# A change to a kernel

A Trainium2 kernel in raw Bass. Each change is traced through the code before it is run; then its result is given, and at the end why.

## The inputs

From the reference program:

~~~python
kernel_name = 'mk_conv_seq_d2_conv_nchw64_dc40f8'
~~~

The reference program's inputs, by name, type and shape:

~~~text
x: float32 [4, 64, 80, 80]
L0_conv_mask: float32 [1, 1, 80, 80]
L1_conv_mask: float32 [1, 1, 80, 80]
~~~

## The kernel

This version passes the check below. Parts that the changes do not touch are left out, as marked.

~~~python
from contextlib import ExitStack
import concourse.bass as bass
from concourse import mybir
F32 = mybir.dt.float32
F16 = mybir.dt.float16
ALU = mybir.AluOpType
ACT = mybir.ActivationFunctionType
AX = mybir.AxisListType
LAYERS, IMAGES, C, SIDE = 2, 4, 64, 80
UNITS = LAYERS * IMAGES
HALF = SIDE // 2
STRIPS, TILES = 3, 14
PITCH = HALF + 2
TW = STRIPS * PITCH
FROWS = TILES + 2
FLEN = FROWS * TW + 4
WRAP = 2 * PITCH
CLEN = TILES * TW + WRAP
GLEN = TW + CLEN
CHUNKS = [(0, 4), (4, 4), (8, 3), (11, 3)]
NK = len(CHUNKS)
ZSCALE = 4096.0
BIG = 1.0e30
FREE = 2
ZFREE = 4
SFREE = 4
EXP_AND_LN = 6
def contextual_attention(nc, x, mask0, mask1, ident, valid, out):
    mid = nc.dram_tensor("mid", (IMAGES, C, SIDE, SIDE), F32, kind="Internal").ap()
    with ExitStack() as ctx:
        def sb(name, shape, dt):
            return ctx.enter_context(nc.sbuf_tensor(name, shape, dt))
        def ps(name, shape):
            return ctx.enter_context(nc.psum_tensor(name, shape, F32))
        def sem(name):
            return ctx.enter_context(nc.semaphore(name))
        G = sb("G", [TW, TILES * GLEN], F32)
        HL = sb("HL", [128, FLEN], F16)
        LH = sb("LH", [128, FLEN], F16)
        H1 = sb("H1", [128, FLEN], F16)
        HV = sb("HV", [128, FLEN], F16)
        XP = sb("XP", [128, TILES * STRIPS, 2 * PITCH], F32)
        Bh = sb("Bh", [TW, TILES * 2 * 128], F16)
        Bl = sb("Bl", [TW, TILES * 2 * 128], F16)
        SQ = sb("SQ", [128, FLEN], F32)
        RB = sb("RB", [TW, TILES * TW], F32)
        BC = sb("BC", [TW, CLEN], F32)
        SH = sb("SH", [TW, SFREE, 4 * TW], F32)
        SHJ = sb("SHJ", [TW, 4 * TW], F32)
        Z = sb("Z", [TW, FREE, 4 * TW], F32)
        Zh = sb("Zh", [TW, ZFREE, 4 * TW], F16)
        Zl = sb("Zl", [TW, ZFREE, 4 * TW], F16)
        BX = sb("BX", [128, FROWS * TW], F32)
        S = BX[0:TW, 0:FREE * 4 * TW].rearrange("p (r n) -> p r n", r=FREE)
        OSB = BX[:, FREE * 4 * TW:].rearrange("p (s w) -> p s w", w=2 * PITCH)
        idn = sb("idn", [128, 128], F32)
        ones = sb("ones", [128, 1], F32)
# ... lines 58 to 62 left out
        nsq = sb("nsq", [TW, TILES], F32)
# ... lines 64 to 68 left out
        R = sb("R", [TW, TILES], F32)
        RA = sb("RA", [TW, UNITS * TILES], F32)
# ... lines 71 to 81 left out
        psM = ps("psM", [128, FREE, 512])
        const_in = sem("const_in")
        cleared = sem("cleared")
# ... lines 85 to 87 left out
        mask_ready = sem("mask_ready")
        x_in = sem("x_in")
        h_inner = sem("h_inner")
        h_made = sem("h_made")
        l_inner = sem("l_inner")
        l_made = sem("l_made")
        f_in = sem("f_in")
        box_step = sem("box_step")
        norm_cols = sem("norm_cols")
        r_step = sem("r_step")
        root_made = sem("root_made")
        r_psum = sem("r_psum")
        r_rows = sem("r_rows")
        blk_psum = sem("blk_psum")
# ... lines 102 to 106 left out
        act_gate = sem("act_gate")
        dve_gate = sem("dve_gate")
        pe_gate = sem("pe_gate")
        sp_gate = sem("sp_gate")
        pool_gate = sem("pool_gate")
        neg_made = sem("neg_made")
        s_read = sem("s_read")
# ... lines 114 to 127 left out
        z_used = sem("z_used")
        o_read = sem("o_read")
        stored = sem("stored")
        NB = NK * TILES
        GROUPS = 4
        PAIRS = TILES // 2
        CLEARED = 10
        BOX_STEPS = 5
        R_STEPS = 7
        LSE_STEPS = 6
        def cols(k, wrap=True):
            s0, n = CHUNKS[k]
            return (s0 + 1) * TW, n * TW + (WRAP if wrap and k == NK - 1 else 0)
        def out_parts(k):
            s0, n = CHUNKS[k]
            for j in range(STRIPS):
                q = [TILES * j + s for s in range(s0, s0 + n + (k == NK - 1)) if s > 0 or j == 0]
                for a in range(2):
                    rows = [r for r in q if 1 - a <= r <= HALF - a]
                    if rows:
                        yield a, j, rows[0] - TILES * j - s0, len(rows), rows[0] - 1 + a
        def pair_of(k, i):
            return (i + PAIRS - 2) % PAIRS if k == NK - 1 else i
        def block_groups(i):
            return [g for g in (2 * i, 2 * i + 1) if g < PAIRS]
        N_OUT = [len(list(out_parts(k))) for k in range(NK)]
        N_X = 6
        N_F = 6
        block = ctx.enter_context(nc.Block())
        @block.sync
        def _(sp):
            sp.dma_start(idn[:, :], ident).then_inc(const_in, 16)
            sp.dma_start(vld[:, :], valid).then_inc(const_in, 16)
            for layer, m in enumerate((mask0, mask1)):
                sp.dma_start(G[layer:layer + 1, 0:SIDE * SIDE],
                             m.rearrange("o c h w -> (o c) (h w)")).then_inc(mask_in, 16)
            def load_image(src):
                for a in range(2):
                    rows = src.rearrange("c (h two) w -> two c h w", two=2)[1 - a]
                    v = XP[64 * a:64 * a + 64, :, :].rearrange("p (t j) w -> p j t w", j=STRIPS)
                    for j in range(STRIPS):
                        lo, hi = max(TILES * j, 1 - a), min(TILES * (j + 1), HALF + 1 - a)
                        h = lo - 1 + a
                        sp.dma_start(v[:, j, lo - TILES * j:hi - TILES * j, 1:1 + SIDE],
                                     rows[:, h:h + hi - lo, :]).then_inc(x_in, 16)
            def lay_out_features(u):
                sp.wait_ge(h_made, 2 * (u + 1))
                sp.wait_ge(l_made, 2 * (u + 1))
                up, n = slice(64, 128), FLEN
                for dst, src in ((HL[0:64, :], LH[up, :]), (LH[0:64, :], HL[up, :]),
                                 (H1[0:64, :], LH[up, :]), (H1[up, 0:n - 1], LH[up, 1:n]),
                                 (HV[0:64, :], LH[up, :]), (HV[up, 0:n - TW], LH[up, TW:n])):
                    sp.dma_start(dst, src).then_inc(f_in, 16)
            def store_chunk(u, k, dst):
                sp.wait_ge(o_read, (u * NK + k + 1) * 2 + 2 * FREE)
                v = OSB[:, :, :].rearrange("p (s j) w -> p j s w", j=STRIPS)
                for a, j, s, n, h in out_parts(k):
                    rows = dst.rearrange("c (h two) w -> two c h w", two=2)[1 - a]
                    sp.dma_start(rows[:, h:h + n, :],
                                 v[64 * a:64 * a + 64, j, s:s + n, 1:1 + SIDE]).then_inc(stored, 16)
            def shift(u, k, t, slot):
                c0, n = cols(k)
                i = (u * NK + k) * TILES + t
                sp.wait_ge(y_made, i + 1)
                sp.wait_ge(y1_made, i + 1)
                sp.dma_start(SH[1:TW, slot, 1:n], G[0:TW - 1, bass.ds(t * GLEN + c0, n - 1)]).then_inc(sh_in[slot], 16)
            def shift_strip(u, k):
                c0, n = cols(k)
                c = u * NK + k
                sp.wait_ge(y1_made, (c + 1) * TILES + SFREE)
                sp.sem_inc(sp_gate, 1)
                sp.wait_ge(z_made, c * TILES + 1)
                above = (TILES - 1) * GLEN + c0 - TW
                sp.dma_start(SHJ[PITCH:TW, 0:n], G[0:TW - PITCH, above:above + n]).then_inc(shj_in, 16)
            def free_image(u):
                sp.wait_ge(h_inner, u + 1)
                sp.wait_ge(l_inner, u + 1)
                sp.wait_ge(box_step, u * BOX_STEPS + 1)
                sp.sem_inc(sp_gate, 1)
                sp.wait_ge(blk_psum, (u + 1) * PAIRS)
            def unit(u, dst, more, image):
                for k in range(NK):
                    with sp.Fori(0, PAIRS // 2) as i:
                        for t in range(4):
                            shift(u, k, 4 * i + t, (2 * k + t) % SFREE)
                    for t in (TILES - 2, TILES - 1):
                        shift(u, k, t, (2 * k + t) % SFREE)
                    if k == 0 and more:
                        lay_out_features(u + 1)
                    if k >= 1:
                        store_chunk(u, k - 1, dst)
                    shift_strip(u, k)
                store_chunk(u, NK - 1, dst)
                if image is not None:
                    free_image(u + 1)
                    sp.wait_ge(stored, (u + 1) * sum(N_OUT) * 16 + 16)
                    load_image(image)
            def one(tensor, b):
                return tensor[bass.ds(b, 1)].rearrange("o c h w -> (o c) h w")
            sp.sem_inc(stored, 16)
            sp.wait_ge(cleared, CLEARED)
            load_image(x[0])
            lay_out_features(0)
# ... lines 231 to 240 left out
            unit(UNITS - 1, out[IMAGES - 1], False, None)
            sp.wait_ge(stored, (UNITS * sum(N_OUT) + 1) * 16)
        @block.tensor
        def _(pe):
            pe.sem_inc(z_used, ZFREE)
            pe.wait_ge(const_in, 32)
            pe.wait_ge(cleared, CLEARED)
            pe.wait_ge(mask_step, 6)
            for t in range(TILES):
                last = pe.matmul(psM[0:TW, 0, 2 * t:2 * t + 2], SQ[0:LAYERS, t * TW:(t + 1) * TW],
                                 idn[0:LAYERS, 0:LAYERS], start=True, stop=True)
            last.then_inc(mask_cols, 1)
            pe.wait_ge(mask_ready, 1)
            def norms(u):
                pe.wait_ge(box_step, (u + 1) * BOX_STEPS)
                pe.wait_ge(lse_rows, u * GROUPS + 1)
                for t in range(TILES):
                    for dy in range(3):
                        last = pe.matmul(psM[0:TW, 0, t:t + 1], BX[64:128, (t + dy) * TW:(t + dy + 1) * TW],
                                         ones[64:128, :], start=(dy == 0), stop=(dy == 2))
                last.then_inc(norm_cols, 1)
            def spread(u, col, made, read, start=0):
                for g in range(GROUPS):
                    if g >= 2:
                        pe.wait_ge(read, u * GROUPS + g - 1 + start)
                    for t in range(4 * g, min(4 * g + 4, TILES)):
                        last = pe.matmul(psM[0:TW, g % 2, (t % 4) * TW:(t % 4 + 1) * TW],
                                         col[:, t:t + 1].to_broadcast([TW, TW]), idn[0:TW, 0:TW],
                                         start=True, stop=True)
                    last.then_inc(made, 1)
            def block_group(u, g):
                if g == 0:
                    pe.wait_ge(r_rows, (u + 1) * GROUPS)
                if g >= 2:
                    pe.wait_ge(blk_l, u * PAIRS + g - 1)
                for t in (2 * g, 2 * g + 1):
                    for b in range(2):
                        xt = XP[:, t * STRIPS:(t + 1) * STRIPS, :].rearrange("p r w -> p (r w)")[:, b:2 * TW:2]
                        o = (t % 2 * 2 + b) * 128
                        last = pe.transpose(psM[0:TW, g % 2, o:o + 128], xt, idn[:, :])
                last.then_inc(blk_psum, 1)
            TERMS = [(HL, LH, dy, dx) for dy in range(3) for dx in range(3)]
            TERMS += [(H1, H1, dy, 0) for dy in range(3)]
            TERMS += [(HV, HV, 0, 2), (HL, HL, 2, 2)]
            def score_tile(u, k, t, par, at):
                s0, w = CHUNKS[k]
                stored = 0
                if isinstance(t, int):
                    first = s0 if s0 % 2 == 0 else s0 - 1
                    stored = w if t < s0 else max(0, t // 2 * 2 - s0) if t < s0 + w else 0
                    if stored and (t == first + 2 or (k == NK - 1 and at == 0)):
                        pe.wait_ge(g_read, (u * NK + k) * TILES + at + FREE)
                pe.wait_ge(g_read, (u * NK + k) * TILES + at + 1)
                for i in range(stored):
# ... lines 295 to 297 left out
                for i, (st, mv, dy, dx) in enumerate(TERMS if n else ()):
                    lo = (s0 + stored + dy) * TW + dx
                    last = pe.matmul(psG[0:TW, par, stored * TW:w * TW], st[:, bass.ds((t + dy) * TW + dx, TW)],
                                     mv[:, lo:lo + n], start=(i == 0), stop=(i == len(TERMS) - 1))
                last.then_inc(g_ready, 1)
            def paste_tile(u, k, t, par, order, first=False, end=False):
                n = cols(k)[1]
                z = (u * NK + k) * TILES + order
                pe.wait_ge(zl_made, z + 1 + FREE)
                for b in range(2):
                    for i, (w, m) in enumerate(((Bh, Zh), (Bl, Zh), (Bh, Zl))):
                        last = pe.matmul(psO[:, k % 2, b, 0:n],
                                         w[:, bass.ds((2 * t + b) * 128, 128)], m[:, par, 0:n],
                                         start=first and i == 0, stop=end and i == 2)
                last.then_inc(z_used, 1)
            def step(u, z, v, b, more=True):
                if z is not None:
                    pe.wait_ge(o_read, (u * NK + z + 1) * 2)
                def pair(i, odd):
                    first, end = isinstance(i, int) and i == 0, isinstance(i, int) and i == PAIRS - 1
                    if b is not None:
                        for par in range(FREE):
                            score_tile(v, b, 2 * pair_of(b, i) + par, par, 2 * i + par)
                    if z is not None:
                        slot = 2 * ((z + odd) % 2)
                        paste_tile(u, z, 2 * i + 1, slot, 2 * i, first=first)
                        paste_tile(u, z, 0 if end else 2 * i + 2, slot + 1, 2 * i + 1, end=end)
                    if z is None and b == NK - 1:
                        for g in block_groups(i):
                            block_group(v, g)
                lone = 2 if b is None else min(PAIRS - 1, (sum(CHUNKS[b]) + 3) // 4 * 2)
                for i in range(lone):
                    pair(i, i % 2)
                if lone < PAIRS - 1:
                    with pe.Fori(lone // 2, PAIRS // 2) as i:
                        pair(2 * i, 0)
                        pair(2 * i + 1, 1)
                if z == 0 and more:
                    scales(v)
                pair(PAIRS - 1, 0)
            def scales(v):
                pe.wait_ge(r_step, (v + 1) * R_STEPS)
                spread(v, R, r_psum, r_rows)
            def log_sums(v):
                pe.wait_ge(lse_dve, (v + 1) * LSE_STEPS)
                pe.wait_ge(blk_l, (v + 1) * PAIRS)
                spread(v, lse, lse_psum, lse_rows, 1)
            def unit(u, more):
                if more:
                    norms(u + 1)
                for k in range(NK + 1 if more else NK):
                    if k == 1 and more:
                        pe.wait_ge(f_in, (u + 2) * N_F * 16)
                    step(u, k if k < NK else None, u + 1, k - 1 if k >= 1 and more else None, more)
                if more:
                    log_sums(u + 1)
            norms(0)
            scales(0)
            pe.wait_ge(f_in, N_F * 16)
            for k in range(NK):
                step(0, None, 0, k)
# ... lines 359 to 363 left out
        def _(act):
# ... lines 365 to 371 left out
            def high_features(u):
                act.wait_ge(x_in, (u + 1) * N_X * 16)
                if not (isinstance(u, int) and u == 0):
                    act.wait_ge(f_in, u * N_F * 16)
                    act.wait_ge(g_ready, u * NB)
                act.activation(LH[64:128, TW:TW * (TILES + 1)].rearrange("p (r w) -> p r w", w=PITCH)[:, :, 1:1 + HALF],
                               XP[64:128, :, 1:1 + SIDE:2], ACT.Copy).then_inc(h_inner, 1)
                act.wait_ge(h_inner, u + 1)
                act.activation(LH[64:128, PITCH:TW], LH[64:128, TILES * TW:TILES * TW + 2 * PITCH],
                               ACT.Copy).then_inc(h_made, 1)
                act.activation(LH[64:128, (TILES + 1) * TW:(TILES + 1) * TW + 2 * PITCH], LH[64:128, TW + PITCH:2 * TW],
                               ACT.Copy).then_inc(h_made, 1)
            def read_rows(u, g, rows, made, read):
                act.wait_ge(made, u * GROUPS + g + 1)
                n = min(4, TILES - 4 * g) * TW
                act.activation(rows[:, 4 * g * TW:4 * g * TW + n], psM[0:TW, g % 2, 0:n], ACT.Copy).then_inc(read, 1)
            def high_blocks(u, g):
                if g == 0:
                    act.wait_ge(z_used, u * NB + ZFREE)
                act.wait_ge(blk_psum, u * PAIRS + g + 1)
                act.activation(Bh[:, g * 512:(g + 1) * 512], psM[0:TW, g % 2, :], ACT.Copy).then_inc(blk_h, 1)
            def score_pair(u, k, j):
                c0, n = cols(k, False)
                c = (u * NK + k) * TILES
                for par in range(FREE if k < NK - 1 else 0):
                    t = 2 * j + par
                    act.wait_ge(max_made, c + t + 1)
                    if par == 0 and not (isinstance(u, int) and u == 0):
                        act.wait_ge(z_made, c + t + 1 - NB + TILES + 2)
                    act.activation(G[:, bass.ds(t * GLEN + c0, n)], psG[0:TW, par, 0:n], ACT.Copy).then_inc(g_read, 1)
                act.wait_ge(neg_made, (u * NK + k) * PAIRS + j + 1)
                for par in range(FREE):
# ... lines 404 to 408 left out
                    for m, e in enumerate(parts):
                        last = act.activation(e, e, ACT.Exp, bias=nm[:, bass.ds(k * TILES + t, 1)],
                                              accum_out=sg[:, bass.ds((k + m) * TILES + t, 1)])
                    last.then_inc(s_read, 1)
            def softmax_tile(u, k, t):
                c0, n = cols(k)
                i = (u * NK + k) * TILES + t
                act.wait_ge(arg_made, i + 2)
                act.sem_inc(act_gate, 1)
                y = G[:, bass.ds(t * GLEN + c0, n)]
                act.activation(y, y, ACT.Exp, bias=nb[:, bass.ds(u * TILES + t, 1)]).then_inc(y_made, 1)
            def high_pair(u, k, i, odd):
                n = cols(k)[1]
                z = (u * NK + k) * TILES + 2 * i
                slot = 2 * ((k + odd) % 2)
                act.wait_ge(z_used, z + 2)
                for j in range(2):
                    act.wait_ge(z_made, z + j + 2)
                    act.activation(Zh[:, slot + j, 0:n], Z[:, j, 0:n], ACT.Copy, scale=ZSCALE).then_inc(zh_made, 1)
            def read_out(u, k):
                c = u * NK + k
                n = cols(k)[1]
                act.wait_ge(z_used, (c + 1) * TILES + ZFREE)
                act.wait_ge(stored, (u * sum(N_OUT) + sum(N_OUT[:k]) + 1) * 16)
                for b in range(2):
                    act.activation(OSB[:, 0:n // PITCH, b:b + 2 * HALF + 1:2],
                                   psO[:, k % 2, b, 0:n].rearrange("p (s w) -> p s w", w=PITCH)[:, :, 0:HALF + 1],
                                   ACT.Copy, scale=0.25 / ZSCALE).then_inc(o_read, 1)
            def step(u, z, v, b, more=True):
                if z is None:
                    if b < NK - 1:
                        with act.Fori(0, PAIRS) as i:
                            score_pair(v, b, i)
                        return
                    for i in range(PAIRS):
                        score_pair(v, b, i)
                        for g in block_groups(i):
                            high_blocks(v, g)
                    return
                def pair(i, odd):
                    end = isinstance(i, int) and i == PAIRS - 1
                    if not end:
                        high_pair(u, z, i + 1, odd + 1)
                    elif z + 1 < NK:
                        high_pair(u, z + 1, 0, 0)
                    if z + 1 < NK:
                        softmax_tile(u, z + 1, 2 * i)
                        softmax_tile(u, z + 1, 2 * i + 1)
                    if b is not None:
                        score_pair(v, b, i)
                with act.Fori(0, PAIRS // 2 - 1) as i:
                    pair(2 * i, 0)
                    pair(2 * i + 1, 1)
                if z == 0 and more:
                    scales(v)
                pair(PAIRS - 3, 0)
                pair(PAIRS - 2, 1)
                if z == 0 and more:
                    for g in range(GROUPS):
                        read_rows(v, g, RB, r_psum, r_rows)
                pair(PAIRS - 1, 0)
                read_out(u, z)
            def scales(v):
                act.wait_ge(r_step, v * R_STEPS + 1)
                act.activation(lnn[:, :], nsq[:, :], ACT.Ln).then_inc(root_made, 1)
                act.wait_ge(root_made, 2 * v + 1)
                act.activation(root[:, :], lnn[:, :], ACT.Exp, scale=0.5).then_inc(root_made, 1)
            def log_sums(v):
                act.wait_ge(lse_dve, v * LSE_STEPS + 2)
                act.activation(ed[:, :], df[:, :], ACT.Exp).then_inc(lse_act, 1)
                act.wait_ge(lse_dve, v * LSE_STEPS + 4)
                act.activation(lns[:, :], tot[:, :], ACT.Ln).then_inc(lse_act, 1)
            def unit(u, more):
                for t in range(TILES):
                    if t % 2 == 0 and t // 2 < GROUPS:
                        read_rows(u, t // 2, BC, lse_psum, lse_rows)
                    if t == 2 * GROUPS:
                        act.wait_ge(lse_rows, (u + 1) * GROUPS + 1)
                        act.activation(BC[:, TILES * TW:CLEN], BC[:, PITCH:TW], ACT.Copy).then_inc(lse_wrap, 1)
                    if t == TILES - 4 and more:
                        high_features(u + 1)
                    softmax_tile(u, 0, t)
                high_pair(u, 0, 0, 0)
                for k in range(NK + 1 if more else NK):
                    step(u, k if k < NK else None, u + 1, k - 1 if k >= 1 and more else None, more)
                if more:
                    log_sums(u + 1)
            act.wait_ge(cleared, CLEARED)
            high_features(0)
            scales(0)
            for g in range(GROUPS):
                read_rows(0, g, RB, r_psum, r_rows)
            for k in range(NK):
                step(0, None, 0, k)
            log_sums(0)
            with act.Fori(0, UNITS - 1) as u:
                unit(u, True)
            unit(UNITS - 1, False)
        def box_sums(eng, p0, p1, step, base):
            wide, tall = (TILES + 2) * TW, TILES * TW
            sq, bx = SQ[p0:p1, :], BX[p0:p1, :]
            eng.tensor_tensor(bx[:, 0:wide], sq[:, 0:wide], sq[:, 1:wide + 1], ALU.add).then_inc(step, 1)
            eng.wait_ge(step, base + 1)
            eng.tensor_tensor(bx[:, 0:wide], bx[:, 0:wide], sq[:, 2:wide + 2], ALU.add).then_inc(step, 1)
            eng.wait_ge(step, base + 2)
            eng.tensor_tensor(sq[:, 0:tall], bx[:, 0:tall], bx[:, TW:TW + tall], ALU.add).then_inc(step, 1)
            eng.wait_ge(step, base + 3)
            eng.tensor_tensor(sq[:, 0:tall], sq[:, 0:tall], bx[:, 2 * TW:2 * TW + tall], ALU.add).then_inc(step, 1)
        @block.vector
        def _(dve):
            for tile, value in ((XP[:, :, :], 0.0), (HL[:, :].bitcast(F32), 0.0), (LH[:, :].bitcast(F32), 0.0),
                                (H1[:, :].bitcast(F32), 0.0), (HV[:, :].bitcast(F32), 0.0), (ones[:, :], 1.0),
                                (SH[:, :, :], 0.0), (SHJ[:, :], 0.0)):
                dve.memset(tile, value).then_inc(cleared, 1)
            dve.sem_inc(zl_made, FREE)
            dve.sem_inc(arg_made, 1)
            dve.sem_inc(z_made, 1)
            dve.memset(SQ[0:LAYERS, :], 0.0).then_inc(mask_step, 1)
            dve.wait_ge(mask_in, 32)
            dve.wait_ge(mask_step, 1)
            m = G[0:LAYERS, 0:SIDE * SIDE].rearrange("p (h w) -> p h w", w=SIDE)
            f = SQ[0:LAYERS, 0:FROWS * TW].rearrange("p (r j w) -> p j r w", j=STRIPS, w=PITCH)
            for j in range(STRIPS):
                lo, hi = max(TILES * j - 1, 0), min(TILES * j + TILES + 1, HALF)
                r = lo - (TILES * j - 1)
                last = dve.tensor_copy(f[:, j, r:r + hi - lo, 1:1 + HALF], m[:, 2 * lo:2 * hi:2, 0:SIDE:2])
            last.then_inc(mask_step, 1)
            dve.wait_ge(mask_step, 2)
            box_sums(dve, 0, LAYERS, mask_step, 2)
            dve.memset(G[:, :].rearrange("p (t c) -> p t c", c=GLEN)[:, :, 0:TW], 0.0)
            dve.wait_ge(mask_cols, 1)
            dve.wait_ge(const_in, 32)
            dve.tensor_scalar(mmc[:, :, :], psM[0:TW, 0, 0:LAYERS * TILES].rearrange("p (t l) -> p l t", l=LAYERS),
                              0.0, None, ALU.is_equal).then_inc(mask_ready, 1)
            dve.wait_ge(mask_ready, 1)
            for layer in range(LAYERS):
                last = dve.tensor_tensor(mmc[:, layer, :], mmc[:, layer, :], vld[:, :], ALU.mult)
            last.then_inc(mask_ready, 1)
            dve.wait_ge(mask_ready, 2)
            for u in range(UNITS):
                at = slice(u * TILES, (u + 1) * TILES)
                dve.tensor_scalar(mm20[:, at], mmc[:, u // IMAGES, :], 20.0, None, ALU.mult).then_inc(mask_ready, 1)
                dve.tensor_scalar(nb[:, at], mmc[:, u // IMAGES, :], -1.0, BIG, ALU.add, ALU.mult).then_inc(mask_ready, 1)
            dve.tensor_scalar(big[:, :], vld[:, :], -2.0 * BIG, BIG, ALU.mult, ALU.add).then_inc(mask_ready, 1)
            dve.wait_ge(mask_ready, 2 + 2 * UNITS + 1)
            def low_features(u):
                dve.wait_ge(h_inner, u + 1)
                inner = lambda a: a[64:128, TW:TW * (TILES + 1)].rearrange("p (r w) -> p r w", w=PITCH)[:, :, 1:1 + HALF]
                dve.tensor_tensor(inner(HL), XP[64:128, :, 1:1 + SIDE:2], inner(LH), ALU.subtract).then_inc(l_inner, 1)
                dve.wait_ge(l_inner, u + 1)
                dve.tensor_copy(HL[64:128, PITCH:TW], HL[64:128, TILES * TW:TILES * TW + 2 * PITCH]).then_inc(l_made, 1)
                dve.tensor_copy(HL[64:128, (TILES + 1) * TW:(TILES + 1) * TW + 2 * PITCH],
                                HL[64:128, TW + PITCH:2 * TW]).then_inc(l_made, 1)
            def squared_norms(u):
                dve.wait_ge(norm_cols, u + 1)
                dve.tensor_scalar(nsq[:, :], psM[0:TW, 0, 0:TILES], 1e-8, None, ALU.max).then_inc(r_step, 1)
            def scales(u):
                at = u * R_STEPS
                dve.wait_ge(root_made, 2 * (u + 1))
                dve.reciprocal(rcp[:, :], root[:, :]).then_inc(r_step, 1)
                dve.wait_ge(r_step, at + 2)
                dve.tensor_tensor(quo[:, :], nsq[:, :], rcp[:, :], ALU.mult).then_inc(r_step, 1)
                dve.wait_ge(r_step, at + 3)
                dve.tensor_tensor(nrm2[:, :], quo[:, :], root[:, :], ALU.add).then_inc(r_step, 1)
                dve.wait_ge(r_step, at + 4)
                dve.reciprocal(rcp[:, :], nrm2[:, :]).then_inc(r_step, 1)
                dve.wait_ge(r_step, at + 5)
                mm = mm20[:, bass.ds(u * TILES, TILES)]
                dve.tensor_tensor(R[:, :], rcp[:, :], mm, ALU.mult).then_inc(r_step, 1)
                dve.tensor_tensor(RA[:, bass.ds(u * TILES, TILES)], rcp[:, :], mm, ALU.mult).then_inc(r_step, 1)
            def low_blocks(u, g):
                dve.wait_ge(blk_h, u * PAIRS + g + 1)
                at = slice(g * 512, (g + 1) * 512)
                dve.tensor_tensor(Bl[:, at], psM[0:TW, g % 2, :], Bh[:, at], ALU.subtract).then_inc(blk_l, 1)
            def score_pair(u, k, j):
                s0, w = CHUNKS[k]
                n = w * TW
                c = (u * NK + k) * TILES
                for par in range(FREE):
                    dve.wait_ge(g_ready, c + 2 * j + par + 1)
                    dve.wait_ge(s_read, c + 2 * j + par + 1)
                    dve.sem_inc(dve_gate, 1)
                    dve.tensor_tensor_reduce(S[:, par, 0:n], psG[0:TW, par, 0:n], RB[:, s0 * TW:s0 * TW + n], 1.0, 0.0,
                                             ALU.mult, ALU.max, mx[:, par:par + 1]).then_inc(max_made, 1)
                dve.wait_ge(max_made, c + 2 * j + 2)
                dve.tensor_scalar(nm[:, bass.ds(k * TILES + 2 * pair_of(k, j), 2)], mx[:, :], -1.0, None, ALU.mult).then_inc(neg_made, 1)
                if k == NK - 1:
                    for par in range(FREE):
                        at = (2 * pair_of(k, j) + par) * GLEN + cols(k)[0]
                        dve.tensor_copy(G[:, bass.ds(at, n)], psG[0:TW, par, 0:n]).then_inc(g_read, 1)
            def log_sums(u):
                at = u * LSE_STEPS
                by_tile = lambda a: a.rearrange("p (k t) -> p t k", t=TILES)
                dve.wait_ge(s_read, (u + 1) * NB + FREE)
                last = slice((NK - 1) * TILES, NK * TILES)
                dve.tensor_reduce(nM[:, :], by_tile(nm[:, :]), AX.X, ALU.min).then_inc(lse_dve, 1)
                dve.tensor_tensor(sg[:, last], sg[:, last], sg[:, NK * TILES:], ALU.add)
                dve.wait_ge(lse_dve, at + 1)
                dve.tensor_tensor(df[:, :].rearrange("p (k t) -> p k t", t=TILES),
                                  nM[:, :].unsqueeze(1).to_broadcast([TW, NK, TILES]),
                                  nm[:, :].rearrange("p (k t) -> p k t", t=TILES), ALU.subtract).then_inc(lse_dve, 1)
                dve.wait_ge(lse_act, u * 2 + 1)
                dve.tensor_tensor(df[:, :], ed[:, :], sg[:, 0:NK * TILES], ALU.mult).then_inc(lse_dve, 1)
                dve.wait_ge(lse_dve, at + 3)
                dve.tensor_reduce(tot[:, :], by_tile(df[:, :]), AX.X, ALU.add).then_inc(lse_dve, 1)
                dve.wait_ge(lse_act, u * 2 + 2)
                dve.tensor_tensor(tot[:, :], lns[:, :], nM[:, :], ALU.subtract).then_inc(lse_dve, 1)
                dve.wait_ge(lse_dve, at + 5)
                dve.tensor_tensor(lse[:, :], tot[:, :], big[:, :], ALU.max).then_inc(lse_dve, 1)
            def argument(u, k, t):
                c0, n = cols(k)
                g = G[:, bass.ds(t * GLEN + c0, n)]
                dve.scalar_tensor_tensor(out=g, in0=g, scalar=RA[:, bass.ds(u * TILES + t, 1)], in1=BC[:, c0 - TW:c0 - TW + n],
                                         op0=ALU.mult, op1=ALU.subtract).then_inc(arg_made, 1)
            def sum_pair(u, k, i):
                c0, n = cols(k)
                c = u * NK + k
                end = isinstance(i, int) and i == PAIRS - 1
                dve.wait_ge(y1_made, c * TILES + (TILES if end else 2 * i + 3) + SFREE)
                dve.wait_ge(zh_made, c * TILES + 2 * i + FREE)
                dve.wait_ge(zl_made, c * TILES + 2 * i + FREE)
                for j in range(2):
                    t = 0 if end and j == 1 else 2 * i + 1 + j
                    if end and j == 1:
                        dve.wait_ge(shj_in, (c + 1) * 16)
                        above = SHJ[:, 0:n]
                    else:
                        above = G[:, bass.ds((t - 1) * GLEN + c0 - TW, n)]
                    dve.tensor_tensor(Z[:, j, 0:n], G[:, bass.ds(t * GLEN + c0, n)], above, ALU.add).then_inc(z_made, 1)
            def low_pair(u, k, i, odd):
                n = cols(k)[1]
                slot = 2 * ((k + odd) % 2)
                for j in range(2):
                    dve.wait_ge(zh_made, (u * NK + k) * TILES + 2 * i + j + 1 + FREE)
                    dve.scalar_tensor_tensor(out=Zl[:, slot + j, 0:n], in0=Z[:, j, 0:n], scalar=ZSCALE,
                                             in1=Zh[:, slot + j, 0:n], op0=ALU.mult, op1=ALU.subtract).then_inc(zl_made, 1)
            def step(u, z, v, b, more=True):
                if z is None:
                    if b < NK - 1:
                        with dve.Fori(0, PAIRS) as i:
                            score_pair(v, b, i)
                        return
                    for i in range(PAIRS):
                        score_pair(v, b, i)
                        for g in block_groups(i):
                            low_blocks(v, g)
                    return
                def pair(i, odd):
                    end = isinstance(i, int) and i == PAIRS - 1
                    low_pair(u, z, i, odd)
                    if isinstance(i, int):
                        if not end:
                            sum_pair(u, z, i + 1)
                        elif z + 1 < NK:
                            sum_pair(u, z + 1, 0)
                    else:
                        sum_pair(u, z, i + 1)
                    if z + 1 < NK:
                        argument(u, z + 1, 2 * i)
                        argument(u, z + 1, 2 * i + 1)
                    if b is not None:
                        score_pair(v, b, i)
                with dve.Fori(0, PAIRS // 2 - 1) as i:
                    pair(2 * i, 0)
                    pair(2 * i + 1, 1)
                if z == 0 and more:
                    squared_norms(v)
                pair(PAIRS - 3, 0)
                if z == 0 and more:
                    scales(v)
                pair(PAIRS - 2, 1)
                pair(PAIRS - 1, 0)
            def unit(u, more):
                dve.wait_ge(lse_rows, u * GROUPS + 2)
                dve.wait_ge(wrap_made, u + 1)
                dve.sem_inc(dve_gate, 1)
                for t in range(TILES):
                    argument(u, 0, t)
                sum_pair(u, 0, 0)
                if more:
                    low_features(u + 1)
                dve.wait_ge(lse_wrap, u + 1)
                dve.sem_inc(dve_gate, 1)
                for k in range(NK + 1 if more else NK):
                    if k == 1 and more:
                        dve.wait_ge(r_rows, (u + 2) * GROUPS)
                        dve.sem_inc(dve_gate, 1)
                    step(u, k if k < NK else None, u + 1, k - 1 if k >= 1 and more else None, more)
                if more:
                    log_sums(u + 1)
# ... lines 699 to 708 left out
            unit(UNITS - 1, False)
        @block.gpsimd
        def _(pool):
            for tile in (SQ[64:128, :], BX[64:128, :]):
                pool.memset(tile, 0.0).then_inc(cleared, 1)
            pool.sem_inc(y1_made, SFREE)
            def squares(u):
                at = u * BOX_STEPS
                if not (isinstance(u, int) and u == 0):
                    pool.wait_ge(norm_cols, u)
                pool.wait_ge(x_in, (u + 1) * N_X * 16)
                pool.sem_inc(pool_gate, 1)
                f = XP[64:128, :, 1:1 + SIDE:2]
                pool.tensor_tensor(SQ[64:128, TW:TW * (TILES + 1)].rearrange("p (r w) -> p r w", w=PITCH)[:, :, 1:1 + HALF],
                                   f, f, ALU.mult).then_inc(box_step, 1)
                pool.wait_ge(box_step, at + 1)
                pool.sem_inc(pool_gate, 1)
                pool.tensor_copy(SQ[64:128, PITCH:TW], SQ[64:128, TILES * TW:TILES * TW + 2 * PITCH]).then_inc(box_step, 1)
                pool.tensor_copy(SQ[64:128, (TILES + 1) * TW:(TILES + 1) * TW + 2 * PITCH],
                                 SQ[64:128, TW + PITCH:2 * TW]).then_inc(box_step, 1)
                wide = FROWS * TW
                sq, bx = SQ[64:128, :], BX[64:128, :]
                pool.wait_ge(box_step, at + 3)
                if not (isinstance(u, int) and u == 0):
                    pool.wait_ge(s_read, u * NB + FREE)
                    pool.sem_inc(pool_gate, 1)
                pool.tensor_tensor(bx[:, 0:wide], sq[:, 0:wide], sq[:, 1:wide + 1], ALU.add).then_inc(box_step, 1)
                pool.wait_ge(box_step, at + 4)
                pool.tensor_tensor(bx[:, 0:wide], bx[:, 0:wide], sq[:, 2:wide + 2], ALU.add).then_inc(box_step, 1)
            def wrap(u):
                pool.wait_ge(g_read, u * NB + TILES + FREE)
                pool.sem_inc(pool_gate, 1)
                g = G[:, :].rearrange("p (t c) -> p t c", c=GLEN)
                pool.tensor_copy(g[:, :, GLEN - WRAP:GLEN], g[:, :, TW + PITCH:2 * TW]).then_inc(wrap_made, 1)
            def sum_y1(u, k, t, j, i):
                c0, n = cols(k)
                slot = (2 * k + j) % SFREE
                pool.wait_ge(sh_in[slot], (u * (NB // SFREE) + (k * TILES + j) // SFREE + i + 1) * 16)
                g = G[:, bass.ds(t * GLEN + c0, n)]
                pool.tensor_tensor(g, g, SH[:, slot, 0:n], ALU.add).then_inc(y1_made, 1)
            def unit(u, more, image):
                for k in range(NK):
                    with pool.Fori(0, PAIRS // 2) as i:
                        for j in range(4):
                            sum_y1(u, k, 4 * i + j, j, i)
                    for j in range(2):
                        sum_y1(u, k, TILES - 2 + j, j, PAIRS // 2)
                if more:
                    pool.wait_ge(y1_made, (u + 1) * NB + SFREE)
                    pool.wait_ge(z_made, (u + 1) * NB + 1)
                    wrap(u + 1)
                if image:
                    pool.wait_ge(wrap_made, u + 2)
                    squares(u + 2)
                    pool.wait_ge(box_step, (u + 3) * BOX_STEPS)
                    pool.sem_inc(pool_gate, 1)
            pool.wait_ge(cleared, CLEARED)
            squares(0)
            pool.wait_ge(box_step, BOX_STEPS)
            pool.sem_inc(pool_gate, 1)
            wrap(0)
            pool.wait_ge(wrap_made, 1)
            squares(1)
            pool.wait_ge(box_step, 2 * BOX_STEPS)
            pool.sem_inc(pool_gate, 1)
            with pool.Fori(0, UNITS - 2) as u:
                unit(u, True, True)
            unit(UNITS - 2, True, False)
            unit(UNITS - 1, False, False)
def kernel(x, L0_conv_mask, L1_conv_mask):
# ... lines 779 to 791 left out
    ins = [nc.dram_tensor(n, a.shape, mybir.dt.from_np(a.dtype), kind="ExternalInput").ap() for n, a in arrays.items()]
    out = nc.dram_tensor("out", (IMAGES, C, SIDE, SIDE), F32, kind="ExternalOutput").ap()
# ... lines 794 to 796 left out
~~~

## The check

Each version is built for the chip and then run in the instruction-level simulator with its race detector on. The run must end, and the outputs must be finite and agree with the reference within bounds. A version can fail by a data race, a semaphore race, a deadlock, NaN or inf, wrong values, a read of memory that it has not written, or a refusal by the build. The simulator fills memory that was never written with NaN and refuses most reads of bytes that still belong to an earlier tile.

## Change 1, to the kernel above

~~~diff
--- before.py
+++ after.py
@@ -14,6 +14,7 @@
 TW = STRIPS * PITCH
 FROWS = TILES + 2
 FLEN = FROWS * TW + 4
+HT = TILES // 2
 WRAP = 2 * PITCH
 CLEN = TILES * TW + WRAP
 GLEN = TW + CLEN
@@ -92,6 +93,7 @@
         l_inner = sem("l_inner")
         l_made = sem("l_made")
         f_in = sem("f_in")
+        sq_made = sem("sq_made")
         box_step = sem("box_step")
         norm_cols = sem("norm_cols")
         r_step = sem("r_step")
@@ -131,8 +133,9 @@
         NB = NK * TILES
         GROUPS = 4
         PAIRS = TILES // 2
-        CLEARED = 10
-        BOX_STEPS = 5
+        CLEARED = 11
+        SQ_STEPS = 4
+        BOX_STEPS = 2
         R_STEPS = 7
         LSE_STEPS = 6
         def cols(k, wrap=True):
@@ -202,7 +205,8 @@
             def free_image(u):
                 sp.wait_ge(h_inner, u + 1)
                 sp.wait_ge(l_inner, u + 1)
-                sp.wait_ge(box_step, u * BOX_STEPS + 1)
+                sp.sem_inc(sp_gate, 1)
+                sp.wait_ge(sq_made, (u + 1) * SQ_STEPS)
                 sp.sem_inc(sp_gate, 1)
                 sp.wait_ge(blk_psum, (u + 1) * PAIRS)
             def unit(u, dst, more, image):
@@ -250,14 +254,15 @@
                 last = pe.matmul(psM[0:TW, 0, 2 * t:2 * t + 2], SQ[0:LAYERS, t * TW:(t + 1) * TW],
                                  idn[0:LAYERS, 0:LAYERS], start=True, stop=True)
             last.then_inc(mask_cols, 1)
-            pe.wait_ge(mask_ready, 1)
+            pe.wait_ge(mask_ready, 2)
             def norms(u):
                 pe.wait_ge(box_step, (u + 1) * BOX_STEPS)
                 pe.wait_ge(lse_rows, u * GROUPS + 1)
                 for t in range(TILES):
+                    p0, row = (0, t) if t < HT else (64, t - HT)
                     for dy in range(3):
-                        last = pe.matmul(psM[0:TW, 0, t:t + 1], BX[64:128, (t + dy) * TW:(t + dy + 1) * TW],
-                                         ones[64:128, :], start=(dy == 0), stop=(dy == 2))
+                        last = pe.matmul(psM[0:TW, 0, t:t + 1], BX[p0:p0 + 64, (row + dy) * TW:(row + dy + 1) * TW],
+                                         ones[p0:p0 + 64, :], start=(dy == 0), stop=(dy == 2))
                 last.then_inc(norm_cols, 1)
             def spread(u, col, made, read, start=0):
                 for g in range(GROUPS):
@@ -326,8 +331,12 @@
                         for g in block_groups(i):
                             block_group(v, g)
                 lone = 2 if b is None else min(PAIRS - 1, (sum(CHUNKS[b]) + 3) // 4 * 2)
+                if z == 0 and more:
+                    lone = 4
                 for i in range(lone):
                     pair(i, i % 2)
+                if z == 0 and more:
+                    norms(v)
                 if lone < PAIRS - 1:
                     with pe.Fori(lone // 2, PAIRS // 2) as i:
                         pair(2 * i, 0)
@@ -343,8 +352,6 @@
                 pe.wait_ge(blk_l, (v + 1) * PAIRS)
                 spread(v, lse, lse_psum, lse_rows, 1)
             def unit(u, more):
-                if more:
-                    norms(u + 1)
                 for k in range(NK + 1 if more else NK):
                     if k == 1 and more:
                         pe.wait_ge(f_in, (u + 2) * N_F * 16)
@@ -381,6 +388,16 @@
                                ACT.Copy).then_inc(h_made, 1)
                 act.activation(LH[64:128, (TILES + 1) * TW:(TILES + 1) * TW + 2 * PITCH], LH[64:128, TW + PITCH:2 * TW],
                                ACT.Copy).then_inc(h_made, 1)
+            def squares(u):
+                act.wait_ge(x_in, (u + 1) * N_X * 16)
+                if not (isinstance(u, int) and u == 0):
+                    act.wait_ge(box_step, u * BOX_STEPS)
+                act.sem_inc(act_gate, 1)
+                for p, at, strip, n in ((0, TW, 0, (HT + 1) * STRIPS), (64, 0, (HT - 1) * STRIPS, (HT + 1) * STRIPS),
+                                        (0, PITCH, (TILES - 1) * STRIPS, STRIPS - 1),
+                                        (64, (HT + 1) * TW, 1, STRIPS - 1)):
+                    act.activation(SQ[p:p + 64, at:at + n * PITCH].rearrange("p (r w) -> p r w", w=PITCH)[:, :, 1:1 + HALF],
+                                   XP[64:128, strip:strip + n, 1:1 + SIDE:2], ACT.Square).then_inc(sq_made, 1)
             def read_rows(u, g, rows, made, read):
                 act.wait_ge(made, u * GROUPS + g + 1)
                 n = min(4, TILES - 4 * g) * TW
@@ -459,9 +476,9 @@
                 with act.Fori(0, PAIRS // 2 - 1) as i:
                     pair(2 * i, 0)
                     pair(2 * i + 1, 1)
+                pair(PAIRS - 3, 0)
                 if z == 0 and more:
                     scales(v)
-                pair(PAIRS - 3, 0)
                 pair(PAIRS - 2, 1)
                 if z == 0 and more:
                     for g in range(GROUPS):
@@ -473,37 +490,42 @@
                 act.activation(lnn[:, :], nsq[:, :], ACT.Ln).then_inc(root_made, 1)
                 act.wait_ge(root_made, 2 * v + 1)
                 act.activation(root[:, :], lnn[:, :], ACT.Exp, scale=0.5).then_inc(root_made, 1)
-            def log_sums(v):
+            def log_sums(v, image):
                 act.wait_ge(lse_dve, v * LSE_STEPS + 2)
                 act.activation(ed[:, :], df[:, :], ACT.Exp).then_inc(lse_act, 1)
                 act.wait_ge(lse_dve, v * LSE_STEPS + 4)
                 act.activation(lns[:, :], tot[:, :], ACT.Ln).then_inc(lse_act, 1)
-            def unit(u, more):
+                if image:
+                    squares(v + 1)
+            def unit(u, more, image):
                 for t in range(TILES):
                     if t % 2 == 0 and t // 2 < GROUPS:
                         read_rows(u, t // 2, BC, lse_psum, lse_rows)
                     if t == 2 * GROUPS:
                         act.wait_ge(lse_rows, (u + 1) * GROUPS + 1)
                         act.activation(BC[:, TILES * TW:CLEN], BC[:, PITCH:TW], ACT.Copy).then_inc(lse_wrap, 1)
-                    if t == TILES - 4 and more:
+                    if t == 6 and more:
                         high_features(u + 1)
                     softmax_tile(u, 0, t)
                 high_pair(u, 0, 0, 0)
                 for k in range(NK + 1 if more else NK):
                     step(u, k if k < NK else None, u + 1, k - 1 if k >= 1 and more else None, more)
                 if more:
-                    log_sums(u + 1)
+                    log_sums(u + 1, image)
             act.wait_ge(cleared, CLEARED)
+            act.wait_ge(mask_ready, 1)
+            squares(0)
             high_features(0)
             scales(0)
             for g in range(GROUPS):
                 read_rows(0, g, RB, r_psum, r_rows)
             for k in range(NK):
                 step(0, None, 0, k)
-            log_sums(0)
-            with act.Fori(0, UNITS - 1) as u:
-                unit(u, True)
-            unit(UNITS - 1, False)
+            log_sums(0, True)
+            with act.Fori(0, UNITS - 2) as u:
+                unit(u, True, True)
+            unit(UNITS - 2, True, False)
+            unit(UNITS - 1, False, False)
         def box_sums(eng, p0, p1, step, base):
             wide, tall = (TILES + 2) * TW, TILES * TW
             sq, bx = SQ[p0:p1, :], BX[p0:p1, :]
@@ -518,11 +540,12 @@
         def _(dve):
             for tile, value in ((XP[:, :, :], 0.0), (HL[:, :].bitcast(F32), 0.0), (LH[:, :].bitcast(F32), 0.0),
                                 (H1[:, :].bitcast(F32), 0.0), (HV[:, :].bitcast(F32), 0.0), (ones[:, :], 1.0),
-                                (SH[:, :, :], 0.0), (SHJ[:, :], 0.0)):
+                                (SH[:, :, :], 0.0), (SHJ[:, :], 0.0), (SQ[0:64, :], 0.0)):
                 dve.memset(tile, value).then_inc(cleared, 1)
             dve.sem_inc(zl_made, FREE)
             dve.sem_inc(arg_made, 1)
             dve.sem_inc(z_made, 1)
+            dve.wait_ge(cleared, CLEARED)
             dve.memset(SQ[0:LAYERS, :], 0.0).then_inc(mask_step, 1)
             dve.wait_ge(mask_in, 32)
             dve.wait_ge(mask_step, 1)
@@ -537,20 +560,21 @@
             box_sums(dve, 0, LAYERS, mask_step, 2)
             dve.memset(G[:, :].rearrange("p (t c) -> p t c", c=GLEN)[:, :, 0:TW], 0.0)
             dve.wait_ge(mask_cols, 1)
+            dve.memset(SQ[0:LAYERS, :], 0.0).then_inc(mask_ready, 1)
             dve.wait_ge(const_in, 32)
             dve.tensor_scalar(mmc[:, :, :], psM[0:TW, 0, 0:LAYERS * TILES].rearrange("p (t l) -> p l t", l=LAYERS),
                               0.0, None, ALU.is_equal).then_inc(mask_ready, 1)
-            dve.wait_ge(mask_ready, 1)
+            dve.wait_ge(mask_ready, 2)
             for layer in range(LAYERS):
                 last = dve.tensor_tensor(mmc[:, layer, :], mmc[:, layer, :], vld[:, :], ALU.mult)
             last.then_inc(mask_ready, 1)
-            dve.wait_ge(mask_ready, 2)
+            dve.wait_ge(mask_ready, 3)
             for u in range(UNITS):
                 at = slice(u * TILES, (u + 1) * TILES)
                 dve.tensor_scalar(mm20[:, at], mmc[:, u // IMAGES, :], 20.0, None, ALU.mult).then_inc(mask_ready, 1)
                 dve.tensor_scalar(nb[:, at], mmc[:, u // IMAGES, :], -1.0, BIG, ALU.add, ALU.mult).then_inc(mask_ready, 1)
             dve.tensor_scalar(big[:, :], vld[:, :], -2.0 * BIG, BIG, ALU.mult, ALU.add).then_inc(mask_ready, 1)
-            dve.wait_ge(mask_ready, 2 + 2 * UNITS + 1)
+            dve.wait_ge(mask_ready, 3 + 2 * UNITS + 1)
             def low_features(u):
                 dve.wait_ge(h_inner, u + 1)
                 inner = lambda a: a[64:128, TW:TW * (TILES + 1)].rearrange("p (r w) -> p r w", w=PITCH)[:, :, 1:1 + HALF]
@@ -671,12 +695,12 @@
                 with dve.Fori(0, PAIRS // 2 - 1) as i:
                     pair(2 * i, 0)
                     pair(2 * i + 1, 1)
+                pair(PAIRS - 3, 0)
                 if z == 0 and more:
                     squared_norms(v)
-                pair(PAIRS - 3, 0)
+                pair(PAIRS - 2, 1)
                 if z == 0 and more:
                     scales(v)
-                pair(PAIRS - 2, 1)
                 pair(PAIRS - 1, 0)
             def unit(u, more):
                 dve.wait_ge(lse_rows, u * GROUPS + 2)
@@ -684,9 +708,9 @@
                 dve.sem_inc(dve_gate, 1)
                 for t in range(TILES):
                     argument(u, 0, t)
-                sum_pair(u, 0, 0)
                 if more:
                     low_features(u + 1)
+                sum_pair(u, 0, 0)
                 dve.wait_ge(lse_wrap, u + 1)
                 dve.sem_inc(dve_gate, 1)
                 for k in range(NK + 1 if more else NK):
@@ -712,29 +736,16 @@
             for tile in (SQ[64:128, :], BX[64:128, :]):
                 pool.memset(tile, 0.0).then_inc(cleared, 1)
             pool.sem_inc(y1_made, SFREE)
-            def squares(u):
-                at = u * BOX_STEPS
+            def row_sums(u):
+                n = (HT + 2) * TW
                 if not (isinstance(u, int) and u == 0):
                     pool.wait_ge(norm_cols, u)
-                pool.wait_ge(x_in, (u + 1) * N_X * 16)
+                    pool.wait_ge(s_read, u * NB + FREE)
+                pool.wait_ge(sq_made, (u + 1) * SQ_STEPS)
                 pool.sem_inc(pool_gate, 1)
-                f = XP[64:128, :, 1:1 + SIDE:2]
-                pool.tensor_tensor(SQ[64:128, TW:TW * (TILES + 1)].rearrange("p (r w) -> p r w", w=PITCH)[:, :, 1:1 + HALF],
-                                   f, f, ALU.mult).then_inc(box_step, 1)
-                pool.wait_ge(box_step, at + 1)
-                pool.sem_inc(pool_gate, 1)
-                pool.tensor_copy(SQ[64:128, PITCH:TW], SQ[64:128, TILES * TW:TILES * TW + 2 * PITCH]).then_inc(box_step, 1)
-                pool.tensor_copy(SQ[64:128, (TILES + 1) * TW:(TILES + 1) * TW + 2 * PITCH],
-                                 SQ[64:128, TW + PITCH:2 * TW]).then_inc(box_step, 1)
-                wide = FROWS * TW
-                sq, bx = SQ[64:128, :], BX[64:128, :]
-                pool.wait_ge(box_step, at + 3)
-                if not (isinstance(u, int) and u == 0):
-                    pool.wait_ge(s_read, u * NB + FREE)
-                    pool.sem_inc(pool_gate, 1)
-                pool.tensor_tensor(bx[:, 0:wide], sq[:, 0:wide], sq[:, 1:wide + 1], ALU.add).then_inc(box_step, 1)
-                pool.wait_ge(box_step, at + 4)
-                pool.tensor_tensor(bx[:, 0:wide], bx[:, 0:wide], sq[:, 2:wide + 2], ALU.add).then_inc(box_step, 1)
+                pool.tensor_tensor(BX[:, 0:n], SQ[:, 0:n], SQ[:, 1:n + 1], ALU.add).then_inc(box_step, 1)
+                pool.wait_ge(box_step, u * BOX_STEPS + 1)
+                pool.tensor_tensor(BX[:, 0:n], BX[:, 0:n], SQ[:, 2:n + 2], ALU.add).then_inc(box_step, 1)
             def wrap(u):
                 pool.wait_ge(g_read, u * NB + TILES + FREE)
                 pool.sem_inc(pool_gate, 1)
@@ -759,16 +770,16 @@
                     wrap(u + 1)
                 if image:
                     pool.wait_ge(wrap_made, u + 2)
-                    squares(u + 2)
+                    row_sums(u + 2)
                     pool.wait_ge(box_step, (u + 3) * BOX_STEPS)
                     pool.sem_inc(pool_gate, 1)
             pool.wait_ge(cleared, CLEARED)
-            squares(0)
+            row_sums(0)
             pool.wait_ge(box_step, BOX_STEPS)
             pool.sem_inc(pool_gate, 1)
             wrap(0)
             pool.wait_ge(wrap_made, 1)
-            squares(1)
+            row_sums(1)
             pool.wait_ge(box_step, 2 * BOX_STEPS)
             pool.sem_inc(pool_gate, 1)
             with pool.Fori(0, UNITS - 2) as u:
~~~

### Trace

1. Hunks in order.
 - `HT = 7`; new semaphore `sq_made`; `CLEARED` 11, `SQ_STEPS` 4, `BOX_STEPS` 2.
 - `free_image`: waits on `sq_made` in place of `box_step`.
 - PE: `mask_ready` wait becomes 2; `norms` reads both halves of BX and moves to after pair 3 of step 0.
 - ACT: new `squares` (XP to SQ); `scales` one pair later; `log_sums` ends in `squares`; `high_features` at t == 6; last units split.
 - DVE: memset of SQ[0:64], wait on `cleared`, second memset of SQ[0:2], `mask_ready` numbers; `squared_norms` and `scales` one pair later; `low_features` before `sum_pair`.
 - Pool: `row_sums` replaces `squares`.

2. Counts. `cleared`: DVE has nine memsets (XP, HL, LH, H1, HV, ones, SH, SHJ, SQ[0:64]) and Pool two, so 11 is reached. `mask_ready`: memset 1, `is_equal` 2, mult 3, then 16 and 1 make 20, which is `3 + 2 * UNITS + 1`. PE's wait for 2 still covers the DVE read of psM bank 0 before `norms(0)` writes it.

3. Geometry: TW = 126, PITCH = 42. On partitions 0-63, local row r is frame row r. `(0, TW, 0, 24)` fills rows 1-8 with tile rows 0-7, and `(0, PITCH, 39, 2)` puts tile 13, strips 0 and 1, at columns 42-125 of row 0, as the old copy did. On partitions 64-127, local row q is frame row q + 7. `(64, 0, 18, 24)` fills q 0-7 with tile rows 6-13, and `(64, 8*TW, 1, 2)` puts tile 0, strips 1 and 2, into frame row 15. This matches the old layout. XP strips reach 42, and `1:1+SIDE:2` gives 40 elements against `1:1+HALF`.

4. Is everything that `row_sums` reads written? n = 9*126 = 1134, read to column 1135; FLEN is 2020. Both halves were memset, so pads and gaps are zero. The mask leaves data in SQ[0:2], but `dve.memset(SQ[0:LAYERS, :], 0.0)` follows `wait_ge(mask_cols, 1)`, and ACT starts after `wait_ge(mask_ready, 1)`. The DVE memset of SQ[0:64] and the first one of SQ[0:2] are separated by the `cleared` wait. Mask data in BX[0:2] is dead by then: PE passed `mask_step` 6 before `mask_cols`.

5. `norms`: t = 6 reads BX[0:64] rows 6-8; t = 7 reads BX[64:128] rows 0-2, which are frame rows 7-9; t = 13 reads rows 6-8, frame rows 13-15. Operands share start partitions and `ones` is memset on all 128. The sums agree with the old ones.

6. SQ reuse. `squares(u+2)` waits `box_step` (u+2)*2, so both Pool reads for u+1 are finished. `squares(1)` waits 2, reached by `row_sums(0)`. `row_sums(u+2)` waits `sq_made` (u+3)*4. ACT runs squares 0, 1, then 2-7 in `Fori(0, UNITS - 2)`, and Pool needs exactly 0-7.

7. BX aliases S (columns 0-1007) and OSB (from 1008), and Pool now writes 0-1133 on all partitions. Does that hit scores or pending stores? S is covered by `wait_ge(s_read, u * NB + FREE)`. For OSB, `sq_made` follows ACT's `x_in` wait, whose loads were issued after `stored` reached `(u + 1) * sum(N_OUT) * 16 + 16`. The stores of unit u are therefore done.

8. Norms now read BX in mid step 0. ACT's next OSB write, `read_out(u, 0)`, waits for all 14 pastes in `z_used`; the last of these follows norms on PE, and the Trainium skill's TensorE page has matmuls complete in program order. DVE's next S write waits for `g_ready`, incremented by later score tiles. Both accesses are ordered. `norm_cols` orders the next `row_sums`.

9. psM bank 0: `norms(u+1)` waits `lse_rows` (u+1)*4+1, so ACT has read all four groups of unit u. The `spread` after it waits seven `r_step`, the first being DVE's read of bank 0.

10. Deadlock in step 0. PE does pairs 0-3, norms, 4, 5, scales, 6. ACT pair 4 needs `z_used` at 12 = 4 + 8, met by PE pairs 0-3. DVE pair 4 needs `zh_made` 12 = 2 + 10, met by ACT pair 3. DVE then reads norms, and ACT `scales` follows its own pair 4. ACT pair 5 needs `z_used` 14, from PE pair 4, whose Zl came from DVE pair 4. DVE pair 5 precedes its `scales`, and `root_made` was already issued. PE pair 5, then `r_step` 7, then `read_rows`: no cycle. With `lone = 4`, `Fori(2, 3)` covers pairs 4 and 5 exactly.

11. Unit boundaries. ACT in `squares(u+2)` waits for the load, which needs `squares(u+1)`, block transposes and stores, all already released. DVE `low_features(u+1)` waits for `h_inner`; ACT gives it at t = 6, needing only arguments already issued and older counts. SP's `lay_out_features` then gets `l_made`, so `shj_in` is reachable. At start, ACT needs the `cleared` memsets, masks and x. The calls for image 1 and DVE's start lie in left-out lines.

12. XP reload: `free_image(u+1)` waits `sq_made` (u+2)*4, the squares of the image being replaced, plus the high, low and transpose readers. The removed `box_step` wait guarded only Pool's old XP read, which is gone.

13. Are two row tiles now writing one PSUM bank? The matmul for t = 6 uses partitions 0-63, the next uses 64-127, both into psM bank 0, all four quadrants, with no wait between. The Trainium skill's PSUM page says that different row tiles may not write one bank together, and that small outputs gave silently wrong sums on silicon. The old `norms` used one row tile only. This is a real hardware hazard. Bytes differ (columns 6 and 7), and PE queue order covers them for a byte-level detector. Whether the simulator's bank check separates row tiles of the same engine is not shown, so this stays open.

14. Legality: ACT reads partitions 64-127 and writes 0-63 from dim 0, aligned and within SBUF. The Trainium skill's ScalarE page calls cheap functions filler in every table set and lists square at the lowest error budget, so Square beside Exp and Ln is plausible. Pool touches SBUF only. The added semaphore needs no SBUF space.

15. Forecast: data and ordering hold. The riskiest new access is Pool's write over OSB columns 1008-1133, closed by `sp.wait_ge(stored, (u + 1) * sum(N_OUT) * 16 + 16)` through `x_in` and `sq_made`. The remaining doubt is the row-tile pair in bank 0, which would be met first as a PSUM bank conflict. A pass is more likely than not.

Verdict before the run: it passes the check (chance of passing: 64 in 100).

### Result

The version failed with a data race.

~~~text
PsumBankConflict: PSUM bank conflict (core 0): PE WRITE(psM) and the earlier PE WRITE(psM) both use PSUM bank 6, partitions 0-31, and nothing orders them: the earlier instruction is PE instruction #35 and engine PE is only synchronized with PE instructions through #14. PSUM collision: two Tensor Engine matmuls from different row tiles (stationary operands at SBUF partitions 0 and 64, tiling mode 64x128) write the same PSUM bank quadrant (partitions 0-125 and 0-125) without ordering. The PE array runs different row tiles of one tiling mode concurrently; on trn2 this is NRT error 1004 (PSUM_COLLISION) at 4 or more fp32 columns per matmul and silently wrong sums at 1-2 columns.
Prior Instruction I-2630 :  PE Matmult out=[dt.float32@psM_set+6:[[1024, 126], [1, 1]]] in=[dt.float32@ones_set:[[1, 64], [1, 1]], dt.float32@BX_set+1008:[[2016, 64], [1, 126]]] start_tensor_calc=False stop_tensor_calc=True tile_size=(64, 128) tile_position=(0, 0) 
Current Instruction I-2631 :  PE Matmult out=[dt.float32@psM_set+7:[[1024, 126], [1, 1]]] in=[dt.float32@ones_set+64:[[1, 64], [1, 1]], dt.float32@BX_set+129024:[[2016, 64], [1, 126]]] start_tensor_calc=True stop_tensor_calc=False tile_size=(64, 128) tile_position=(64, 0) 
~~~

## Trying a fix

Step 13 found this: PE instruction #35 is `t = 6`, `dy = 2` (`psM_set+6`, tile position 0) and I-2631 is `t = 7` (`psM_set+7`, position 64), both in bank 6. Each half needs its own bank; `psM` has two, and the existing waits cover both.

~~~diff
--- before.py
+++ after.py
@@ -262,5 +262,5 @@
                     p0, row = (0, t) if t < HT else (64, t - HT)
                     for dy in range(3):
-                        last = pe.matmul(psM[0:TW, 0, t:t + 1], BX[p0:p0 + 64, (row + dy) * TW:(row + dy + 1) * TW],
+                        last = pe.matmul(psM[0:TW, p0 // 64, row:row + 1], BX[p0:p0 + 64, (row + dy) * TW:(row + dy + 1) * TW],
                                          ones[p0:p0 + 64, :], start=(dy == 0), stop=(dy == 2))
                 last.then_inc(norm_cols, 1)
@@ -586,5 +586,6 @@
             def squared_norms(u):
                 dve.wait_ge(norm_cols, u + 1)
-                dve.tensor_scalar(nsq[:, :], psM[0:TW, 0, 0:TILES], 1e-8, None, ALU.max).then_inc(r_step, 1)
+                dve.tensor_scalar(nsq[:, :].rearrange("p (b t) -> p b t", t=HT), psM[0:TW, :, 0:HT],
+                                  1e-8, None, ALU.max).then_inc(r_step, 1)
             def scales(u):
                 at = u * R_STEPS
~~~

Rows at partitions 0 and 64 now write different banks. Bank 1 is free: `lse_rows` counts all four reads of the previous unit, and `log_sums` had waited for `blk_l`. The single DVE read of both banks precedes `r_step`, which `scales` awaits before `spread`. Column order in `nsq` is unchanged. Remaining risks are the read across two banks, Square in the active table set, and a fault elsewhere in the change that the conflict hid. Chance of passing: 80 in 100.

The patched version passed the check.

The run confirms that one bank per half removes the conflict and that no further fault of the change shows in this check; the patched version was not run on a chip. The patch is a cure: it adds no wait, keeps both 64-row halves of the change, and gives up only the second bank of `psM` during `norms`, which no other instruction uses there. That `lse_rows` at `u * GROUPS + 1` means all four reads rests on one initial increment in left-out lines; the printed code only implies it, since `norms(0)` waits for 1 before any of those reads. A wait between the halves inside `norms` would be the other place.

## Why change 1 failed

The rule that decides the case is on the Trainium skill's PSUM page: different row tiles may not access one PSUM bank at the same time, and software has to keep them apart. Before the change, `norms` read `BX[64:128, ...]` throughout, a single row tile, so queue order sufficed. A chip would be harmed: the page reports silently wrong sums for outputs of 1-2 columns, and these have one.

The trace in hindsight. Step 13 found the exact pair and called it a real hazard, but then left it open: "PE queue order covers them for a byte-level detector". It left undecided whether the simulator's bank check separates row tiles of one engine; the run shows that it does, and the result counts the conflict as a data race. Differing columns excuse nothing under the rule that step 13 itself cites, and the loop over `t` holds no wait where `p0` changes.

Step 15 then said "data and ordering hold", which contradicts step 13, and ranked the Pool write over OSB as the riskiest new access. Steps 8 and 9 deal with reuse of BX and of bank 0 against other engines and do not bear on this pair. Step 9's wait on `lse_rows` counts the reads of all four groups, so it also frees the second bank that the patched version uses. The counts of steps 2, 3, 4 and 10 hold.

To carry over. When a change splits matmul operands between row tiles, here at start partitions 0 and 64, check that different row tiles of one tiling mode never write the same PSUM bank and quadrant without a wait or an explicit drain between them. Distinct columns and program order on TensorE do not make it safe.
